# A change to a kernel

A Trainium2 kernel in Tile. Each change is traced through the code before it is run; then its result is given, and at the end why.

## The inputs

From the reference program:

~~~python
kernel_name = 'mk_adaln_ffn_d2_seqx_r4_0cfc04'
~~~

The reference program's inputs, by name, type and shape:

~~~text
x: float32 [128, 64, 512]
cond_2048: float32 [128, 512]
L0_cond_W_ih: float32 [512, 1536]
L0_cond_W_hh: float32 [512, 1536]
L0_cond_b_ih: float32 [1536]
L0_cond_b_hh: float32 [1536]
L0_ffn_weight: float32 [512, 512]
L0_ffn_bias: float32 [512]
L1_cond_b: float32 [512]
L1_ffn_gate_w: float32 [64, 512]
L1_ffn_w_gate: float32 [64, 512, 352]
L1_ffn_w_up: float32 [64, 512, 352]
L1_ffn_w_down: float32 [64, 352, 512]
L1_ffn_sw_gate: float32 [512, 704]
L1_ffn_sw_up: float32 [512, 704]
L1_ffn_sw_down: float32 [704, 512]
~~~

## The kernel

This version passes the check below. Parts that the changes do not touch are left out, as marked.

~~~python
from contextlib import ExitStack, nullcontext
import concourse.bass as bass
import concourse.tile as tile
from concourse import mybir
from concourse.masks import make_identity
from concourse._compat import with_exitstack
F32 = mybir.dt.float32
BF16 = mybir.dt.bfloat16
I32 = mybir.dt.int32
U8 = mybir.dt.uint8
F32R = mybir.dt.float32r
AF = mybir.ActivationFunctionType
ALU = mybir.AluOpType
AX = mybir.AxisListType
PSUM = bass.MemoryType.PSUM
DRAM = bass.MemoryType.DRAM
P = 128
B = 128
T = 64
D = 512
KD = D // P
NE = 64
TOPK = 6
CAP = 64
EI = 352
SI = 704
NT = B * T
NPAD = 64
TW = D + NE
DS = 16
NSL = D // 2 // DS
EPS = 1e-10
def expert_chunks():
    return [(c * P, min(P, EI - c * P)) for c in range((EI + P - 1) // P)]
# ... lines 35 to 57 left out
):
    nc = tc.nc
    dram = ctx.enter_context(tc.tile_pool(name="dram", bufs=1, space=DRAM))
    x1c = dram.tile([2 * NSL, T, B, DS], F32, name="x1c")
    tab = dram.tile([NT + NPAD, TW], F32, name="tab")
    tzd = dram.tile([2 * NSL, 2, T, DS, T // 2], F32, name="tzd")
    xts = dram.tile([T // 2, P, D], F32, name="xts")
    const = ctx.enter_context(tc.tile_pool(name="const", bufs=1))
    ident = const.tile([P, P], F32, name="ident")
    make_identity(nc, ident)
    before = const.tile([P, P], BF16, name="before")
# ... lines 69 to 78 left out
    ci = const.tile([P, 1], I32, name="ci")
    nc.gpsimd.iota(ci, pattern=[[0, 1]], base=0, channel_multiplier=1)
    c2i = const.tile([P, CAP], I32, name="c2i")
    nc.gpsimd.iota(c2i, pattern=[[2, CAP]], base=0, channel_multiplier=0)
    def load_rows(dst, src):
        return nc.sync.dma_start(out=dst, in_=src.rearrange("(k p) n -> p k n", p=P))
    conv = ExitStack()
    tzs, xcs = [], []
    cb = conv.enter_context(
        tc.tile_pool(name="cb", bufs=1, side="right", reuse_waits="tile")
    ).tile([P, D], F32, name="cb")
    def conv_buffers(i):
        cv = conv.enter_context(
            tc.tile_pool(name=f"cv{i}", bufs=1, side="right", reuse_waits="tile")
        )
        tz = cv.tile([P, 2, 2, DS, T // 2], F32, name=f"tz{i}")
        tzs.append(tz)
        xcs.append(cv.tile([P, B, DS], F32, name=f"xc{i}"))
    def clear(i):
        nc.gpsimd.memset(tzs[i], 0.0)
    NCB = 4
# ... lines 100 to 102 left out
    out_t = out[0:NT, :].rearrange("(b t) d -> t b d", t=T)
    HALVES = [(0, T // 2), (1, 0)]
    def toeplitz(q):
# ... lines 106 to 117 left out
        )
    def load_toeplitz(sl):
        for hf in range(2):
            for u, s0 in HALVES:
                (nc.sync if sl < NCB else nc.gpsimd).dma_start(
                    out=tzs[sl % NCB][2 * s0 + hf :: 2, hf, u], in_=tzd[2 * sl + hf, u, s0:]
                )
    def load_steps(sl, steps):
        for hf in range(2):
            nc.sync.dma_start(
                out=xcs[sl % NCB][2 * steps.start + hf : 2 * steps.stop : 2],
                in_=x1c[2 * sl + hf, steps],
            )
    TAIL = 2
    def load_piece(sl):
        load_toeplitz(sl)
        load_steps(sl, slice(0, T))
    LAST = 16
    grouped = []
    def conv_group(sl, g, ps):
        ps = ps.rearrange("p (j h t) -> p j h t", j=4, h=2)
        for j in range(4):
# ... lines 140 to 150 left out
    HK = KD // 2
    HD = D // 2
    gis_ = ExitStack()
    ps_gi = gis_.enter_context(tc.tile_pool(name="ps_gi", bufs=1, space=PSUM))
    with (
        tc.tile_pool(name="io0", bufs=3) as io0,
        tc.tile_pool(name="xp", bufs=2) as xpp,
        tc.tile_pool(name="gi", bufs=9) as gip,
        tc.tile_pool(name="gt", bufs=2) as gtp,
        tc.tile_pool(name="el0", bufs=2) as el0,
        tc.tile_pool(name="w0", bufs=1) as w0,
        tc.tile_pool(name="ps_gh", bufs=1, space=PSUM) as ps_gh,
        tc.tile_pool(name="ps_f", bufs=1, space=PSUM) as ps_f,
    ):
        xps, xns = {}, {}
        def load_pair(t, queue=nc.gpsimd):
            xp = xpp.tile([P, 2, KD, B], F32, name="xp")
            queue.dma_start(out=xp, in_=xT[t : t + 2].rearrange("t p k b -> p t k b"))
            xps[t] = xp
        def load_x(t):
            xn = io0.tile([P, D], F32, name="xn")
            (nc.sync if t < 3 else nc.gpsimd).dma_start(out=xn, in_=x[:, t, :])
            xns[t] = xn
        xps[0] = xpp.tile([P, 2, KD, B], F32, name="xp")
        h = el0.tile([P, D], F32, name="h")
        whh = [w0.tile([P, KD, D], F32, name=f"whh{c}") for c in range(3)]
        sgn = w0.tile([P, KD, D], F32R, name="sgn")
        bhn = w0.tile([P, D], F32, name="bhn")
        fb = w0.tile([P, D], F32, name="fb")
        scale = w0.tile([P, 1], F32, name="scale")
        zrow = w0.tile([NPAD, TW], F32, name="zrow")
        ones = w0.tile([P, P], F32, name="ones")
        part = w0.tile([P, T], F32, name="part")
        total = w0.tile([P, 1], F32, name="total")
        half = w0.tile([P, 1], F32, name="half")
        nhalf = w0.tile([P, 1], F32, name="nhalf")
        wi_ = ExitStack()
        wi = wi_.enter_context(tc.tile_pool(name="wi", bufs=1))
        bi = wi.tile([P, 3 * D], F32, name="bi")
        wih = [
            [wi.tile([P, HK, D], F32, name=f"wih{c}{k}") for k in range(2)] if c else
            [[wi.tile([P, HK, HD], F32, name=f"wih0{k}{n}") for n in range(2)] for k in range(2)]
            for c in range(3)
        ]
        def block(c, k, n):
            return wih[c][k][:, :, n * HD : (n + 1) * HD] if c else wih[c][k][n]
        xc0 = xcs[0].rearrange("p b e -> p (b e)")
        cols = [slice(c * D, (c + 1) * D) for c in range(3)]
        def repeated(dst, row):
            nc.sync.dma_start(out=dst, in_=row.partition_broadcast(P))
        def load_block(k, n):
            load_rows(wih[0][k][n], w_ih[k * HD : (k + 1) * HD, n * HD : (n + 1) * HD])
        def load_half(c, k):
            load_rows(wih[c][k], w_ih[k * HD : (k + 1) * HD, cols[c]])
# ... lines 205 to 217 left out
        for c in (0, 2, 1):
            repeated(bi[:, cols[c]], b_ih[cols[c]])
            if c != 2:
                bh[c] = el0.tile([P, D], F32, name="r")
# ... lines 222 to 236 left out
        ps = ps_f.tile([P, D], F32, name="psf")
# ... lines 238 to 240 left out
        def prepare(c):
            w11, w12, w21, w22 = (block(c, k, n) for k in range(2) for n in range(2))
            t1, t2, t4 = (wi.tile([P, HK, HD], F32, name=f"t{n}{c}") for n in (1, 2, 4))
            in_order(nc.vector.tensor_sub, t1, w12, w11)
            in_order(nc.vector.tensor_sub, t2, w22, t1)
            in_order(nc.vector.tensor_sub, w12, w22, w12)
            in_order(nc.vector.tensor_sub, t4, w21, t2)
            wsum[c] = {1: w11, 2: w21, 3: w22, 4: t4, 5: t1, 6: t2, 7: w12}
        summed, chain = [], []
        def in_order(op, *operands):
            with tc.issue_after(summed[-1].ins) if summed else nullcontext():
                summed.append(op(*operands))
        def first_biases(t):
            for c in (0, 2, 1):
                b = bi[:, cols[c]]
                if t == 0 and c in bh:
                    in_order(nc.vector.tensor_add, b, b, bh[c])
                in_order(nc.vector.tensor_add, gis[t, c], gis[t, c], b)
        def first_products(c, xp):
            for t in range(2):
                gis[t, c] = gip.tile([P, 2, HD], F32, name="gi").rearrange("p h d -> p (h d)")
            accs = {}
            for k in range(2):
                for n in range(2):
                    for t in range(2):
                        if k == 0:
                            accs[t, n] = ps_gi.tile(
# ... lines 268 to 284 left out
        def pair_operands(t):
            xp = xps.pop(t)
            x11, x12 = xp[:, 0, :HK], xp[:, 0, HK:]
            x21, x22 = xp[:, 1, :HK], xp[:, 1, HK:]
            s = xpp.tile([P, 3, HK, B], F32, name="xs")
            s1, s2, s4 = s[:, 0], s[:, 1], s[:, 2]
            engine = nc.gpsimd
            engine.tensor_add(s1, x21, x22)
            engine.tensor_sub(s2, s1, x11)
            engine.tensor_sub(x21, x11, x21)
            engine.tensor_sub(s4, x12, s2)
            return {1: x11, 2: x12, 3: s4, 4: x22, 5: s1, 6: s2, 7: x21}
        class Chunk:
            def __init__(self, t, c, ops):
                self.c, self.ops, self.ws = c, ops, wsum[c]
                self.g = [gip.tile([P, 2, HD], F32, name="gi") for _ in range(2)]
                gis[t, c], gis[t + 1, c] = (g.rearrange("p h d -> p (h d)") for g in self.g)
                self.ps = {}
            def product(self, n):
# ... lines 304 to 312 left out
                if first:
                    self.ps[name] = ps_gi.tile([P, D], F32, name=name)[:, :HD]
# ... lines 315 to 327 left out
                both = ps.unsqueeze(1).to_broadcast([P, 2, HD])
                b = bi[:, cols[self.c]].rearrange("p (h d) -> p h d", h=2)
                if n == 1:
                    self.p1 = gtp.tile([P, 2, HD], F32, name="p1")
                    add(self.p1, both, b)
                elif n == 6:
                    self.u2 = gtp.tile([P, 2, HD], F32, name="u2")
                    add(self.u2, both, self.p1)
                elif n == 7:
                    self.u3 = gtp.tile([P, HD], F32, name="u3")
# ... lines 338 to 346 left out
        def input_gates():
            prev = None
            xp = xps.pop(0)
            for c in (0, 2, 1):
# ... lines 351 to 358 left out
            for t in range(2, T, 2):
                ops = pair_operands(t)
                for c in (0, 2, 1):
                    cur = Chunk(t, c, ops)
                    for n in (1, 6, 7, 3, 2, 4, 5):
                        which = prev if n == 3 else cur
                        if which:
                            which.product(n)
                            yield
                    prev = cur
            prev.product(3)
            yield
        def turned_up(src):
            ps = ps_f.tile([P, D], F32, name="psf").rearrange("p (k b) -> p k b", k=KD)
            for k in range(KD):
                nc.tensor.transpose(ps[:, k, :], src[:, k * P : (k + 1) * P], ident)
            return ps
        def transposed(src):
            ps = turned_up(src)
            hT = el0.tile([P, KD, B], F32, name="hT")
            nc.scalar.copy(hT, ps)
            return hT
        def parts(hT):
            hi = el0.tile([P, KD, B], F32R, name="hhi")
            nc.scalar.copy(hi, hT)
            lo = el0.tile([P, KD, B], F32R, name="hlo")
            nc.vector.tensor_sub(lo, hT, hi)
            return hi, lo
        def ffn(t, pieces, i=None):
            xn = xns.pop(t)
            if t < 3:
                with tc.issue_after(i.ins):
                    nc.vector.tensor_add(xn, xn, fb)
            else:
                nc.gpsimd.tensor_add(xn, xn, fb)
            ps = ps_f.tile([P, D], F32, name="psf")
            for i, piece in enumerate(pieces):
                for k in range(KD):
                    nc.tensor.matmul(
                        ps,
                        piece[:, k, :],
                        sgn[:, k, :],
                        start=(i == 0 and k == 0),
                        stop=(i == 1 and k == KD - 1),
                    )
            if t < T - TAIL:
                x1 = io0.tile([P, D], F32, name="x1")
# ... lines 406 to 408 left out
            if t < T - TAIL:
                nc.sync.dma_start(
                    out=x1c[:, T - 1 - t, :, :].rearrange("q b e -> b q e"),
                    in_=x1.rearrange("b (q e) -> b q e", e=DS),
                )
            if t == T - 1 - TAIL:
                for sl in range(2):
                    load_steps(sl, slice(0, LAST))
                for sl in range(2, NCB):
                    load_piece(sl)
            (nc.gpsimd if t >= T - TAIL else nc.sync).dma_start(out=out_t[t], in_=x1)
            if t == T - 1 - LAST:
                for sl in range(2):
                    load_toeplitz(sl)
                    load_steps(sl, slice(LAST, T))
        stream = input_gates()
        load_x(0)
# ... lines 426 to 430 left out
        def ternary():
            for k in range(KD):
                with tc.issue_after(chain[-1].ins):
                    nc.vector.tensor_reduce(
                        part[:, k * T // KD : (k + 1) * T // KD],
# ... lines 436 to 442 left out
            ps_s = ps_f.tile([P, D], F32, name="psf")
            nc.tensor.matmul(ps_s[:, 0:1], ones, total, start=True, stop=True)
            nc.vector.tensor_scalar(scale, ps_s[:, 0:1], 1.0 / (D * D), None, ALU.mult)
            nc.vector.tensor_scalar(half, scale, EPS, 0.5, ALU.add, ALU.mult)
            nc.vector.tensor_scalar(nhalf, half, -1.0, None, ALU.mult)
            for k in range(KD):
                yield
                neg = el0.tile([P, D], F32, name="z")
                nc.vector.tensor_scalar(neg, wf[:, k, :], nhalf, None, ALU.is_lt)
                nc.vector.scalar_tensor_tensor(sgn[:, k, :], wf[:, k, :], half, neg, ALU.is_gt, ALU.subtract)
        for t in range(T):
            if t + 1 < T:
                load_x(t + 1)
            if t % 2 == 0 and 4 <= t + 4 < T:
                load_pair(t + 4)
            if t == 1:
                clear(0)
                clear(1)
            if 2 <= t < 2 * NSL + 2:
                toeplitz(t - 2)
            if t == T - TAIL:
# ... lines 464 to 467 left out
                tail = conv.enter_context(
                    tc.tile_pool(name="tail", bufs=1, side="right", reuse_waits="tile")
                )
                xl = tail.tile([P, TAIL, D], F32, name="xl")
                tap = tail.tile([P, TAIL, D], F32, name="tap")
                for j in range(TAIL):
                    nc.gpsimd.dma_start(out=tap[:, j], in_=cond[B - 1 - j].partition_broadcast(P))
                last += [xl, tap]
            ps_g = []
            for c in (0, 2, 1):
                ps = ps_gh.tile([P, D], F32, name=f"psgh{c}")
# ... lines 479 to 484 left out
            r = el0.tile([P, D], F32, name="r")
# ... lines 486 to 492 left out
            elif t == 1:
                for _ in range(3):
                    next(signs, None)
            n = el0.tile([P, D], F32, name="n")
            nc.vector.tensor_add(n, ps_n, bhn)
# ... lines 498 to 500 left out
            z = el0.tile([P, D], F32, name="z")
            nc.vector.tensor_add(z, ps_z, gis.pop((t, 1)))
            nc.scalar.activation(z, z, AF.Sigmoid)
            h_new = el0.tile([P, D], F32, name="h")
# ... lines 505 to 509 left out
            for j in range(11 - t % 2):
                next(stream, None)
                if t == 0 and j in (0, 4, 8):
                    next(signs)
            h = h_new
# ... lines 515 to 517 left out
        early = [
            conv_group(0, g, ps_gi.tile([P, D], F32, name=f"ps{n}")) for g, n in enumerate("xyw")
        ]
        with tc.issue_after(grouped[-1].ins):
            turned = turned_up(h)
        early.append(conv_group(0, 3, ps_gi.tile([P, D], F32, name="psz")))
        pieces = parts(turned)
        with tc.issue_after(grouped[-1].ins):
            ffn(T - 1, pieces)
    TH = T // 2
    cum = ctx.enter_context(tc.tile_pool(name="cum", bufs=1)).tile([P, T, NE], U8, name="cum")
    first = ExitStack()
    hids = []
    for h_ in (1, 0):
        hids.insert(
            0,
            first.enter_context(tc.tile_pool(name=f"hid{h_}", bufs=1)).tile(
                [P, TH, D], F32, name=f"hid{h_}"
            ),
        )
    def hid(t):
        return hids[t // TH][:, t % TH, :]
    xl, tap = last
    def tail_products():
        nc.vector.tensor_mul(tap[:, 1], tap[:, 1], xl[:, 0])
        nc.vector.tensor_tensor(
            xl, xl, tap[:, 0].unsqueeze(1).to_broadcast([P, TAIL, D]), ALU.mult
        )
        nc.vector.tensor_add(xl[:, 1], xl[:, 1], tap[:, 1])
    copy = conv.enter_context(tc.tile_pool(name="copy", bufs=1)).tile([P, 4, 2 * DS], F32, name="copy")
    def store_first(d, rows=None):
        for t in range(4):
            nc.gpsimd.dma_start(
                out=tab_t[t, :, d], in_=hid(t)[:, d] if rows is None else rows[:, t]
            )
    cb_h = cb.rearrange("p (q h d) -> p q h d", h=2, d=DS)
    with tc.tile_pool(name="ps_c", bufs=4, space=PSUM) as ps_c:
        for sl in range(NSL):
            if sl >= NCB:
                load_piece(sl)
            if sl == NSL - 1:
                store_first(slice(0, 2 * DS * (NSL - 2)))
                store_first(slice(2 * DS * (NSL - 2), 2 * DS * (NSL - 1)))
            for g in range(DS // 4):
                if early:
                    ps = early.pop(0)
                else:
                    ps = conv_group(sl, g, ps_c.tile([P, D], F32, name="psc"))
                d = slice(g * 4, g * 4 + 4)
                for th in range(2):
                    nc.vector.tensor_tensor(
                        hids[th][:, :, 2 * DS * sl : 2 * DS * (sl + 1)].rearrange(
                            "p t (h d) -> p t h d", h=2
                        )[:, :, :, d],
                        ps[:, :, :, th * TH : (th + 1) * TH].rearrange("p j h t -> p t h j"),
                        cb_h[:, sl, :, d].unsqueeze(1).to_broadcast([P, TH, 2, 4]),
                        ALU.add,
                    )
            if sl >= NCB:
                if sl == NCB:
                    tail_products()
                d = slice(0 if sl == NCB else 2 * DS * sl, 2 * DS * (sl + 1))
                nc.vector.tensor_add(
                    hids[1][:, TH - TAIL :, d], hids[1][:, TH - TAIL :, d], xl[:, :, d]
                )
            if sl == NSL - 1:
                nc.scalar.copy(copy, hids[0][:, :4, D - 2 * DS :])
                store_first(slice(D - 2 * DS, D), copy)
    conv.close()
    gis_.close()
    w1 = ctx.enter_context(tc.tile_pool(name="w1", bufs=1, side="right", reuse_waits="tile"))
    sh = ctx.enter_context(tc.tile_pool(name="sh", bufs=1, side="right"))
    shu = ctx.enter_context(tc.tile_pool(name="shu", bufs=2, side="right"))
    ps_gu = ctx.enter_context(tc.tile_pool(name="ps_gu", bufs=1, space=PSUM))
    ps_y = ctx.enter_context(tc.tile_pool(name="ps_y", bufs=2, space=PSUM))
    full = SI // P
    rest = SI - full * P
    swd = w1.tile([P, full, D], F32, name="swd")
    st4 = w1.tile([P, HK, full * P], F32, name="st4")
    st2 = w1.tile([P, HK, full * P], F32, name="st2")
    st1 = w1.tile([P, HK, full * P], F32, name="st1")
    gw = w1.tile([P, KD, NE], F32, name="gw")
    load_rows(gw, gateT)
    swr = w1.tile([P, KD, 2, rest], F32, name="swr")
    load_rows(swr[:, :, 0, :], sw_gate[:, full * P :])
    load_rows(swr[:, :, 1, :], sw_up[:, full * P :])
    swg = w1.tile([P, KD, full * P], F32, name="swg")
    load_rows(swg, sw_gate[:, : full * P])
    swu = w1.tile([P, KD, full * P], F32, name="swu")
    loaded = load_rows(swu, sw_up[:, : full * P])
    swdr = w1.tile([P, D], F32, name="swdr")
    sws = {1: swg[:, :HK], 2: swg[:, HK:], 3: swu[:, HK:], 4: st4, 5: st1, 6: st2, 7: swu[:, :HK]}
    def prepare_shared(c):
        w11, w12, w21, w22, t4, t1, t2 = (
            w[:, :, c * P : (c + 1) * P]
            for w in (sws[1], sws[7], sws[2], sws[3], st4, st1, st2)
        )
        nc.vector.tensor_sub(t1, w12, w11)
        nc.vector.tensor_sub(t2, w22, t1)
        nc.vector.tensor_sub(w12, w22, w12)
        return nc.vector.tensor_sub(t4, w21, t2)
    NB = 4
    marks = []
    products = []
    def behind(instructions, when=True):
        return tc.issue_after(instructions[-1].ins) if when and instructions else nullcontext()
    NI = T // NB
    QT = NB // 2 * P
    xrows = {}
    def rows_of(i):
        if i in xrows:
            return xrows[i]
        return hids[i * NB // TH][:, i * NB % TH : i * NB % TH + NB, :]
    def winograd(n, accs, lhs, rhs, k0=0):
        name = {1: "x", 2: "x", 6: "y", 7: "w", 4: "w", 5: "z", 3: "z"}[n]
        first = n in (1, 6, 7, 5)
        if first:
            accs[name] = (
                ps_y.tile([P, D], F32, name="y")
                if n == 6
                else ps_gu.tile([P, D], F32, name=f"ps{name}")
            )[:, :QT]
        ps = accs[name]
        for k in range(HK):
            r = rhs(k)
            i = nc.tensor.matmul(
                ps.rearrange("p (j b) -> p j b", b=P) if len(r.shape) == 3 else ps,
                lhs(k),
                r,
                start=(first and k == 0),
                stop=(k == HK - 1),
                skip_group_check=not first,
            )
        products.append(i)
        return ps
    add, mul = nc.vector.tensor_add, nc.vector.tensor_mul
    class Block:
        def __init__(self, c, ops, aT):
            self.c, self.ops, self.aT, self.accs = c, ops, aT[:, c], {}
        def product(self, n):
            ps = winograd(
                n,
                self.accs,
                lambda k: sws[n][:, k, self.c * P : (self.c + 1) * P],
                lambda k: self.ops[n][:, k],
            )
            one, two = self.aT[:, :QT], self.aT[:, QT:]
            if n == 1:
                self.u2 = shu.tile([P, QT], F32, name="u2")
                nc.scalar.copy(self.u2, ps)
            elif n == 6:
                add(self.u2, self.u2, ps)
            elif n == 7:
                self.u3 = sh.tile([P, QT], F32, name="u3")
                self.summed = add(self.u3, ps, self.u2)
            elif n == 5:
                add(two, ps, self.u3)
                mul(two, two, self.g2)
            elif n == 2:
                self.g1 = sh.tile([P, QT], F32, name="g1")
                nc.scalar.activation(self.g1, ps, AF.Silu)
            elif n == 4:
                self.g2 = sh.tile([P, QT], F32, name="g2")
# ... lines 681 to 685 left out
    PLAIN = 2
    sds, downs = {}, []
    def prepare_down():
        t = sh.tile([P, 3 * D], F32, name="space")
        t1, t2, t4 = (
            t[:, n * D : (n + 1) * D].rearrange("p (k d) -> p k d", k=HK) for n in range(3)
        )
        w11, w12 = swd[:, :HK, :HD], swd[:, :HK, HD:]
        w21, w22 = swd[:, HK : 2 * HK, :HD], swd[:, HK : 2 * HK, HD:]
        nc.vector.tensor_sub(t1, w12, w11)
        nc.vector.tensor_sub(t2, w22, t1)
        nc.vector.tensor_sub(w12, w22, w12)
        nc.vector.tensor_sub(t4, w21, t2)
        sds.update({1: w11, 2: w21, 3: w22, 4: t4, 5: t1, 6: t2, 7: w12})
    class Down:
        def __init__(self, p, aT, aTr, space):
            self.p, self.aT, self.aTr, self.accs = p, aT, aTr, {}
            self.steps = [slice(p * QT + j * P, p * QT + (j + 1) * P) for j in range(2)]
            s1, s2 = (
                space[:, (6 + n) * QT : (7 + n) * QT].rearrange("p (k b) -> p k b", k=HK)
                for n in range(2)
            )
            x11, x12 = (aT[:, h_ * HK : (h_ + 1) * HK, self.steps[0]] for h_ in range(2))
            x21, x22 = (aT[:, h_ * HK : (h_ + 1) * HK, self.steps[1]] for h_ in range(2))
            add(s1, x21, x22)
            nc.vector.tensor_sub(s2, s1, x11)
# ... lines 712 to 714 left out
        def last_sum(self):
            s4 = sh.tile([P, QT], F32, name="g1").rearrange("p (k b) -> p k b", k=HK)
            nc.vector.tensor_sub(s4, self.x12, self.ops[6])
            self.ops[3] = s4
        def product(self, n):
            ps = winograd(
                n, self.accs, lambda k: self.ops[n][:, k], lambda k: sds[n][:, k]
            )
            if n == 1:
                self.u2 = shu.tile([P, QT], F32, name="u2")
                nc.scalar.copy(self.u2, ps)
                add(self.u2, self.u2, self.accs["y"])
            elif n == 7:
                self.u3 = sh.tile([P, QT], F32, name="u3")
                add(self.u3, ps, self.u2)
            elif n == 5:
                self.v = sh.tile([P, QT], F32, name="g2")
                downs.append(add(self.v, ps, self.u3))
        def block(self, name):
            if name == "v":
                self.accs["v"] = ps_y.tile([P, D], F32, name="y")[:, :QT]
            j, half_ = self.places[name]
            nc.tensor.matmul(
                self.accs[name],
                self.aT[:, full - 1, self.steps[j]],
                swd[:, full - 1, half_ * HD : (half_ + 1) * HD],
                start=(name == "v"),
                stop=False,
                skip_group_check=name != "v",
            )
        places = {"x": (0, 0), "v": (1, 1), "z": (0, 1), "w": (1, 0)}
        def finish(self, rows, sums):
            for name in ("x", "v", "z", "w"):
                j, half_ = self.places[name]
                part = slice(j * rest, (j + 1) * rest)
                nc.tensor.matmul(
                    self.accs[name],
                    self.aTr[part, self.p],
                    swdr[part, half_ * HD : (half_ + 1) * HD],
                    start=False,
                    stop=True,
                    skip_group_check=name != "v",
                )
            for name, more in (("x", None), ("v", self.v), ("z", self.u2), ("w", self.u2)):
                j, half_ = self.places[name]
                cols = slice(half_ * HD, (half_ + 1) * HD)
                dst = rows[:, 2 * self.p + j, cols]
                if sums is not None:
                    old = sums[:, 2 * self.p + j, cols]
                    if more is not None:
                        add(old, old, more)
                    add(old, self.accs[name], old)
                elif more is None:
                    nc.scalar.copy(dst, self.accs[name])
                else:
                    add(dst, self.accs[name], more)
    def sums_space(i):
        if i < PLAIN:
            return sh.tile([P, 3 * D], F32, name="space")
        if i < NI // 2:
            return rows_of(i - 2).rearrange("p j d -> p (j d)")
        return esp.tile([P, 4 * D], F32, name="es")
    def shared(i, sums=None):
        rows = rows_of(i).rearrange("p j (k b) -> p k j b", k=KD)
        x11, x12 = rows[:, :HK, :2], rows[:, HK:, :2]
        x21, x22 = rows[:, :HK, 2:], rows[:, HK:, 2:]
        space = sums_space(i)
        s = space[:, : 3 * D].rearrange("p (n k j b) -> p n k j b", n=3, k=HK, j=2)
        s1, s2, s4 = s[:, 0], s[:, 1], s[:, 2]
        with behind(marks if i == 0 else downs):
            nc.vector.tensor_add(s1, x21, x22)
        marks.append(nc.vector.tensor_sub(s2, s1, x11))
        if i == PLAIN:
            prepare_down()
        gu = ps_y.tile([P, D], F32, name="y")
# ... lines 790 to 797 left out
        aT = sh.tile([P, full, NB * P], F32, name="aT")
        sg = aT[rest:, full - 1]
        nc.scalar.activation(sg, gu[:rest], AF.Silu)
        aTr = sh.tile([P, 2, P], F32, name="aTr")
        def rest_values():
            for j in range(2):
                part = slice(j * rest, (j + 1) * rest)
                a, b = (
                    v.rearrange("n (p j b) -> n p j b", p=2, j=2)[:, :, j] for v in (sg, gu[rest:])
                )
                mul(aTr[part], a, b)
# ... lines 809 to 811 left out
        yield
        prev = None
        for c in range(full):
            cur = Block(c, ops, aT)
            for n in (1, 6, 7, 3, 2, 4, 5):
                which = prev if n == 3 else cur
                if which:
                    with behind(products, i == 0 and c < 2):
                        which.product(n)
                    yield
                if n == 7 and c == 0:
                    with tc.issue_after(cur.summed.ins):
                        rest_values()
                if n == 7 and i == 0 and c + 1 < full:
                    prepare_shared(c + 1)
            prev = cur
        if i >= PLAIN:
            after = Down(0, aT, aTr, space)
        prev.product(3)
        yield
        if i < PLAIN:
            for p in range(2):
                ys = [
                    ps_y.tile([P, D], F32, name="y")
                    if p == 0
                    else ps_gu.tile([P, D], F32, name=f"ps{'wz'[j]}")
                    for j in range(2)
                ]
                for cs in (range(full - 1), range(full - 1, full)):
                    for j in range(2):
                        for c in cs:
# ... lines 843 to 850 left out
                for j in range(2):
                    part = slice(j * rest, (j + 1) * rest)
                    nc.tensor.matmul(ys[j], aTr[part, p], swdr[part], start=False, stop=True)
                for j in range(2):
                    nc.scalar.copy(hid(i * NB + 2 * p + j), ys[j])
        else:
            for p in range(2):
# ... lines 858 to 869 left out
                    after = Down(1, aT, aTr, space)
                yield
                down.product(3)
                for name in ("x", "w", "z"):
                    down.block(name)
                down.finish(rows_of(i), sums)
                if sums is not None:
                    for t in range(i * NB + 2 * p, i * NB + 2 * p + 2):
                        nc.sync.dma_start(out=out_t[t], in_=sums[:, t % NB])
                yield
    PIECES = 7 * full + 9
    def add_shared(i):
        for t in range(i * NB, i * NB + NB):
            nc.gpsimd.dma_start(out=out_t[t], in_=rows_of(i)[:, t % NB], accum_op=ALU.add)
    with (
        tc.tile_pool(name="sm", bufs=1) as sm,
        tc.tile_pool(name="ps_t1", bufs=2, space=PSUM) as ps_t1,
        tc.tile_pool(name="ps_l", bufs=1, space=PSUM) as ps_l,
    ):
        sc = sm.tile([P, NB, NE + 2], F32, name="sc")
        nc.gpsimd.memset(sc[:, :, NE:], -1.0)
        def turn(t):
            if t in (2, 3):
                ps = ps_y.tile([P, D], F32, name="y")
            else:
                ps = ps_t1.tile([P, D], F32, name="pst1")
            ps = ps.rearrange("p (k b) -> p k b", k=KD)
            for k in range(KD):
                last = nc.tensor.transpose(ps[:, k, :], hid(t)[:, k * P : (k + 1) * P], ident)
            return ps, last
        def route(its, turned={}):
            for i in its:
                for t in range(i * NB, i * NB + NB):
                    ps = turned[t] if t in turned else turn(t)[0]
                    with behind(marks, t in turned):
                        copied = nc.vector.tensor_copy(
                            hid(t).rearrange("p (k b) -> p k b", k=KD), ps
                        )
                    if t == NB - 1:
                        marks.append(copied)
                    if t >= TH:
                        nc.sync.dma_start(out=xts[t - TH], in_=hid(t))
                    yield
            lg = ps_l.tile([P, 2, 2, P], F32, name="lg")
            for n, i in enumerate(its):
                for k in range(KD):
                    for h_ in range(2):
                        nc.tensor.matmul(
                            lg[h_ * NE : (h_ + 1) * NE, n],
                            gw[:, k, :],
                            rows_of(i)[:, 2 * h_ : 2 * h_ + 2, k * P : (k + 1) * P],
                            start=(k == 0),
                            stop=(k == KD - 1),
                        )
            def logits(n):
                ls = sh.tile([P, QT], F32, name="g2").rearrange("p (j b) -> p j b", j=2)
                nc.scalar.copy(ls, lg[:, n])
                return ls
            ls = logits(0)
            yield
            for n, i in enumerate(its):
                if len(its) == 1:
                    lgT = ps_l.tile([P, 2, 2, P], F32, name="lg")[:, 0]
                else:
                    lgT = ps_t1.tile([P, D], F32, name="pst1")[:, :QT].rearrange(
# ... lines 935 to 939 left out
                nmax = sm.tile([P, NB], F32, name="nmax")
                nc.vector.tensor_reduce(nmax, lgT, AX.X, ALU.max)
                scn = sc[:, :, :NE]
                nc.vector.tensor_tensor(
                    scn, lgT, nmax.unsqueeze(2).to_broadcast([P, NB, NE]), ALU.subtract
                )
                nc.scalar.activation(scn, scn, AF.Exp)
                yield
                ssum = sm.tile([P, NB], F32, name="ssum")
                nc.vector.tensor_reduce(ssum, scn, AX.X, ALU.add)
                nc.vector.reciprocal(ssum, ssum)
                nc.vector.tensor_tensor(
                    scn, scn, ssum.unsqueeze(2).to_broadcast([P, NB, NE]), ALU.mult
                )
                yield
                top = sm.tile([P, NB, 8], F32, name="top")
                rep = sm.tile([P, NB, NE + 2], F32, name="rep")
                for a in range(2):
                    nc.sync.dma_start(
                        out=tab_t[i * NB + 2 * a : i * NB + 2 * a + 2, :, D:].rearrange(
                            "t b e -> b t e"
                        ),
                        in_=sc[:, a::2, :NE],
                    )
                for r in range(NB):
                    nc.vector.max(top[:, r], sc[:, r, :NE])
                nc.vector.memset(top[:, :, TOPK:], -1.0)
                if n + 1 < len(its):
                    ls = logits(n + 1)
                yield
                for j in range(NB):
                    t, r = i * NB + j, 2 * (j % 2) + j // 2
                    nc.vector.match_replace(rep[:, r], top[:, r], sc[:, r], -5.0)
                    if t == 0:
                        nc.vector.tensor_scalar(
                            cum[:, t, :], rep[:, r, :NE], -5.0, None, ALU.is_equal
                        )
                    else:
# ... lines 978 to 987 left out
        def put_rows(i):
            if i < NI:
                with tc.issue_after(loaded.ins):
                    for t in range(i * NB, i * NB + NB):
                        (nc.gpsimd if i == 1 else nc.sync).dma_start(
                            out=tab_t[t, :, :D], in_=hid(t)
                        )
        for i in range(1, 3):
            put_rows(i)
        load_rows(swd, sw_down[: full * P, :])
        for j in range(2):
            nc.sync.dma_start(out=swdr[j * rest : (j + 1) * rest, :], in_=sw_down[full * P :, :])
        ahead = route([0])
        for _ in range(NB):
            next(ahead)
        with tc.issue_after(marks[-1].ins):
            marks.append(prepare_shared(0))
        second = {}
        for t in (NB, NB + 1):
            second[t], last = turn(t)
        with tc.issue_after(last.ins):
            next(ahead)
        for i in range(NI // 2):
            put_rows(2 * i + 3)
            put_rows(2 * i + 4)
            def routing():
                if i == 0:
                    yield from ahead
                its = [r for r in (2 * i + 1, 2 * i + 2) if r < NI]
                yield from route(its, second if i == 0 else {})
            routing_ = routing()
            done = 0
            for n, _ in enumerate(shared(i)):
                if done * PIECES <= n * 20:
                    with behind(products or marks, i == 0):
                        next(routing_, None)
                    done += 1
            for _ in routing_:
                pass
            add_shared(i)
    first.close()
    slots = ctx.enter_context(tc.tile_pool(name="slots", bufs=1, reuse_waits="tile"))
    xrp = []
    def row_buffer(side):
        xrp.append(
            ctx.enter_context(
                tc.tile_pool(name=f"xr{len(xrp)}", bufs=1, side=side, reuse_waits="tile")
            )
        )
    def load_xrows(i):
        if i < NI:
            xrows[i] = xrp[i % 2].tile([P, NB, D], F32, name="xr")
            nc.sync.dma_start(
                out=xrows[i], in_=xts[i * NB - TH : (i + 1) * NB - TH].rearrange("t p d -> p t d")
            )
    row_buffer("left")
    load_xrows(NI // 2)
    esp = ctx.enter_context(tc.tile_pool(name="es", bufs=1, reuse_waits="tile"))
    wexs = []
    def expert_buffers(side):
        wexs.append(
            ctx.enter_context(
                tc.tile_pool(name=f"wex{len(wexs)}", bufs=1, side=side, reuse_waits="tile")
            )
        )
# ... lines 1053 to 1058 left out
    def load_gate_up(q):
        if q < NE // 2:
            for e in (2 * q, 2 * q + 1):
                wg = wexs[e % 4].tile([P, KD, EI], F32, name="wg")
                load_rows(wg, w_gate[e])
                wu = wexs[e % 4].tile([P, KD, EI], F32, name="wu")
                load_rows(wu, w_up[e])
                weights[e] = [wg, wu]
    def load_down(q):
        if q < NE // 2:
            for e in (2 * q, 2 * q + 1):
                wd = wexs[e % 4].tile([P, len(ech), D], F32, name="wd")
                load_rows(wd[:, :efull, :], w_down[e, : efull * P, :])
                nc.sync.dma_start(out=wd[:n_last, efull, :], in_=w_down[e, efull * P :, :])
                weights[e].append(wd)
    weights = {}
    for q in range(2):
        load_gate_up(q)
        load_down(q)
    load_xrows(NI // 2 + 1)
    NPAIR = NE // 2
    QB = 7
    NB_ = (NPAIR + QB - 1) // QB
    W = T + 3
    idxp = slots.tile([P, NPAIR], I32, name="idxp")
    idxo = slots.tile([CAP, NPAIR], I32, name="idxo")
    with (
        tc.tile_pool(name="cnt", bufs=1, reuse_waits="tile") as cn,
        tc.tile_pool(name="oh", bufs=2, reuse_waits="tile") as ohp,
        tc.tile_pool(name="le", bufs=2, reuse_waits="tile") as lep,
        tc.tile_pool(name="ps_b", bufs=1, space=PSUM) as ps_bp,
        tc.tile_pool(name="ps_n", bufs=2, space=PSUM) as ps_n,
    ):
        def span(g):
            return g * QB, min(QB, NPAIR - g * QB)
        def count_slots():
            bf = cn.tile([P, 1], F32, name="bf")
            nc.vector.tensor_copy(bf, ci)
            cf = cn.tile([P, 1], F32, name="cf")
            nc.vector.tensor_copy(cf, bf)
            nc.vector.tensor_scalar(cf[CAP:], cf[CAP:], float(CAP), None, ALU.subtract)
            c2 = cn.tile([P, CAP], BF16, name="c2")
            nc.vector.tensor_copy(c2, c2i)
            nrow = cn.tile([P, NE], BF16, name="nrow")
            nc.vector.tensor_copy(nrow, cum[:, T - 1, :])
            ps_b = ps_bp.tile([P, NE], F32, name="psb")
            nc.tensor.matmul(ps_b, before, nrow, start=True, stop=True)
            carry = cn.tile([P, NE], BF16, name="carry")
            nc.vector.tensor_scalar(carry, ps_b, float(CAP + 1), None, ALU.min)
            shift = cn.tile([P, NE], F32, name="shift")
            nc.vector.scalar_tensor_tensor(shift, carry, -2.0, nrow, ALU.mult, ALU.subtract)
            shiftb = cn.tile([P, NE], BF16, name="shiftb")
            nc.vector.tensor_scalar(shiftb, shift, 1.0, None, ALU.add)
            pos = cn.tile([P, W, NE], BF16, name="pos")
# ... lines 1113 to 1119 left out
            cnt = cn.tile([P, NPAIR], F32, name="cnt")
            row = cn.tile([P, NPAIR], F32, name="row")
            one = cn.tile([P, NPAIR], F32, name="one")
            def mark(g):
# ... lines 1124 to 1126 left out
                far = ohp.tile([P, 2 * QB, CAP], BF16, name="far")
# ... lines 1128 to 1133 left out
                inrow = ohp.tile([P, 2 * QB, CAP], BF16, name="inrow")
# ... lines 1135 to 1144 left out
            for g in range(NB_):
                q0, nq = span(g)
                inrow = marks.pop(g)
                found = ps_n.tile([P, QB, W], F32, name="found")
# ... lines 1149 to 1157 left out
                thr = lep.tile([P, QB], F32, name="thr")
# ... lines 1159 to 1161 left out
                le = lep.tile([P, QB, T], F32, name="le")
# ... lines 1163 to 1175 left out
            past = cn.tile([P, 1], F32, name="past")
# ... lines 1177 to 1190 left out
    gat = ctx.enter_context(tc.tile_pool(name="gat", bufs=3, reuse_waits="tile"))
    ex = ctx.enter_context(tc.tile_pool(name="ex", bufs=2, reuse_waits="tile"))
    ps_e = ctx.enter_context(tc.tile_pool(name="ps_e", bufs=1, space=PSUM))
    def gather(q):
        rows = gat.tile([P, TW], F32, name="rows")
        nc.gpsimd.indirect_dma_start(
            out=rows,
            out_offset=None,
            in_=tab,
            in_offset=bass.IndirectOffsetOnAxis(ap=idxp[:, q : q + 1], axis=0),
        )
        return rows
    halves = [slice(j * CAP, (j + 1) * CAP) for j in range(2)]
    gathered = {0: gather(0), 1: gather(1)}
    class Pair:
        def __init__(self, q):
            self.q = q
        def inputs(self):
# ... lines 1209 to 1211 left out
            ps = ps_e.tile([P, D], F32, name="py").rearrange("p (k b) -> p k b", k=KD)
            for k in range(KD):
                nc.tensor.transpose(ps[:, k, :], rows[:, k * P : (k + 1) * P], ident)
            self.xeT = ex.tile([P, KD, P], F32, name="xeT")
            i = nc.vector.tensor_copy(self.xeT, ps)
            self.rw = ex.tile([P, 1], F32, name="rw")
# ... lines 1218 to 1222 left out
        def gate_up(self):
# ... lines 1224 to 1226 left out
            pg = ps_e.tile([P, EI], F32, name="pg")
            pu = ps_e.tile([P, EI], F32, name="pu")
# ... lines 1229 to 1238 left out
            self.a = a = ex.tile([P, EI], F32, name="a")
            nc.scalar.activation(a, pg, AF.Silu)
            nc.vector.scalar_tensor_tensor(a, a, self.rw, pu, ALU.mult, ALU.mult)
        def turn(self):
            load_gate_up(self.q + 2)
            ps = ps_e.tile([P, D], F32, name="py").rearrange("p (k b) -> p k b", k=KD)
            for c, (i0, n) in enumerate(ech):
                nc.tensor.transpose(ps[:n, c, :], self.a[:, i0 : i0 + n], ident)
            self.aeT = aeT = ex.tile([P, len(ech), P], F32, name="aeT")
            nc.vector.tensor_copy(aeT[:, :efull, :], ps[:, :efull, :])
            nc.vector.tensor_copy(aeT[:n_last, efull, :], ps[:n_last, efull, :])
        def down(self):
            q = self.q
            py = ps_e.tile([P, D], F32, name="py")
# ... lines 1253 to 1262 left out
            ys = ex.tile([P, D], F32, name="ys")
# ... lines 1264 to 1274 left out
    EPIECES = 3 * NPAIR + 1
# ... lines 1276 to 1292 left out
    SPREAD = 23
    slot = due = 0
    for i in range(NI // 2 + 1, NI):
        n = i - NI // 2 - 1
        sums = None
        if i == NI - 1:
            sums = xrp[(i + 1) % 2].tile([P, NB, D], F32, name="xr")
# ... lines 1300 to 1310 left out
def kernel(**inputs):
# ... lines 1312 to 1314 left out
    def arr(a):
        return np.ascontiguousarray(np.asarray(a))
# ... lines 1317 to 1320 left out
    ins = {
        "x": arr(x),
        "xT": arr(x.transpose(1, 2, 0).reshape(T, KD, P, B).transpose(0, 2, 1, 3)),
        "cond": arr(cond),
        "taps": taps,
        "w_ih": arr(inputs["L0_cond_W_ih"]),
# ... lines 1327 to 1342 left out
    for name, a in ins.items():
        arrays[f"in_{name}_dram"] = a
        args.append(
            nc.dram_tensor(
# ... lines 1347 to 1349 left out
    args.append(nc.dram_tensor("out_0_dram", (NT + NPAD, D), F32, kind="ExternalOutput").ap())
# ... lines 1351 to 1355 left out
~~~

## The check

Each version is built for the chip and then run in the instruction-level simulator with its race detector on. The run must end, and the outputs must be finite and agree with the reference within bounds. A version can fail by a data race, a semaphore race, a deadlock, NaN or inf, wrong values, a read of memory that it has not written, or a refusal by the build. The simulator fills memory that was never written with NaN and refuses most reads of bytes that still belong to an earlier tile. Tile gives a tile its slot at its first write; tiles of one tag take their slots in the order in which the code first writes them, while other ready work may be reordered; a deadlock over slots is found when the kernel is built.

## Change 1, to the kernel above

~~~diff
--- before.py
+++ after.py
@@ -544,7 +544,7 @@
             xl, xl, tap[:, 0].unsqueeze(1).to_broadcast([P, TAIL, D]), ALU.mult
         )
         nc.vector.tensor_add(xl[:, 1], xl[:, 1], tap[:, 1])
-    copy = conv.enter_context(tc.tile_pool(name="copy", bufs=1)).tile([P, 4, 2 * DS], F32, name="copy")
+    copy = tap[:, 0, : 16 * DS].rearrange("p (t d) -> p t d", t=4)
     def store_first(d, rows=None):
         for t in range(4):
             nc.gpsimd.dma_start(
@@ -556,8 +556,7 @@
             if sl >= NCB:
                 load_piece(sl)
             if sl == NSL - 1:
-                store_first(slice(0, 2 * DS * (NSL - 2)))
-                store_first(slice(2 * DS * (NSL - 2), 2 * DS * (NSL - 1)))
+                store_first(slice(0, D - 4 * DS))
             for g in range(DS // 4):
                 if early:
                     ps = early.pop(0)
@@ -580,9 +579,11 @@
                 nc.vector.tensor_add(
                     hids[1][:, TH - TAIL :, d], hids[1][:, TH - TAIL :, d], xl[:, :, d]
                 )
-            if sl == NSL - 1:
-                nc.scalar.copy(copy, hids[0][:, :4, D - 2 * DS :])
-                store_first(slice(D - 2 * DS, D), copy)
+            for n in range(2):
+                if sl == NSL - 2 + n:
+                    d = slice(2 * DS * sl, 2 * DS * (sl + 1))
+                    nc.scalar.copy(copy[:, :, n * 2 * DS : (n + 1) * 2 * DS], hids[0][:, :4, d])
+        store_first(slice(D - 4 * DS, D), copy)
     conv.close()
     gis_.close()
     w1 = ctx.enter_context(tc.tile_pool(name="w1", bufs=1, side="right", reuse_waits="tile"))
@@ -596,22 +597,31 @@
     st4 = w1.tile([P, HK, full * P], F32, name="st4")
     st2 = w1.tile([P, HK, full * P], F32, name="st2")
     st1 = w1.tile([P, HK, full * P], F32, name="st1")
+    swg, swu = [None, None], [None, None]
+    others = slice(P, full * P)
+    for sw in (swg, swu):
+        sw[1] = w1.tile([P, KD, (full - 1) * P], F32, name="sw")
     gw = w1.tile([P, KD, NE], F32, name="gw")
     load_rows(gw, gateT)
     swr = w1.tile([P, KD, 2, rest], F32, name="swr")
     load_rows(swr[:, :, 0, :], sw_gate[:, full * P :])
     load_rows(swr[:, :, 1, :], sw_up[:, full * P :])
-    swg = w1.tile([P, KD, full * P], F32, name="swg")
-    load_rows(swg, sw_gate[:, : full * P])
-    swu = w1.tile([P, KD, full * P], F32, name="swu")
-    loaded = load_rows(swu, sw_up[:, : full * P])
+    for sw, src in ((swg, sw_gate), (swu, sw_up)):
+        sw[0] = w1.tile([P, KD, P], F32, name="sw")
+        load_rows(sw[0], src[:, :P])
+    for sw, src in ((swg, sw_gate), (swu, sw_up)):
+        loaded = load_rows(sw[1], src[:, others])
     swdr = w1.tile([P, D], F32, name="swdr")
-    sws = {1: swg[:, :HK], 2: swg[:, HK:], 3: swu[:, HK:], 4: st4, 5: st1, 6: st2, 7: swu[:, :HK]}
+    sums_ = {4: st4, 5: st1, 6: st2}
+    blocks = {1: (swg, 0), 2: (swg, 1), 3: (swu, 1), 7: (swu, 0)}
+    def weights_of(n, c):
+        if n in sums_:
+            return sums_[n][:, :, c * P : (c + 1) * P]
+        sw, h_ = blocks[n]
+        at = max(c - 1, 0) * P
+        return sw[min(c, 1)][:, h_ * HK : (h_ + 1) * HK, at : at + P]
     def prepare_shared(c):
-        w11, w12, w21, w22, t4, t1, t2 = (
-            w[:, :, c * P : (c + 1) * P]
-            for w in (sws[1], sws[7], sws[2], sws[3], st4, st1, st2)
-        )
+        w11, w12, w21, w22, t4, t1, t2 = (weights_of(n, c) for n in (1, 7, 2, 3, 4, 5, 6))
         nc.vector.tensor_sub(t1, w12, w11)
         nc.vector.tensor_sub(t2, w22, t1)
         nc.vector.tensor_sub(w12, w22, w12)
@@ -658,7 +668,7 @@
             ps = winograd(
                 n,
                 self.accs,
-                lambda k: sws[n][:, k, self.c * P : (self.c + 1) * P],
+                lambda k: weights_of(n, self.c)[:, k],
                 lambda k: self.ops[n][:, k],
             )
             one, two = self.aT[:, :QT], self.aT[:, QT:]
@@ -764,6 +774,8 @@
                     if more is not None:
                         add(old, old, more)
                     add(old, self.accs[name], old)
+                    if self.p == 1:
+                        nc.sync.dma_start(out=out_t[(NI - 1) * NB + 2 + j, :, cols], in_=old)
                 elif more is None:
                     nc.scalar.copy(dst, self.accs[name])
                 else:
@@ -823,7 +835,8 @@
                     with tc.issue_after(cur.summed.ins):
                         rest_values()
                 if n == 7 and i == 0 and c + 1 < full:
-                    prepare_shared(c + 1)
+                    with tc.issue_after(cur.summed.ins):
+                        prepare_shared(c + 1)
             prev = cur
         if i >= PLAIN:
             after = Down(0, aT, aTr, space)
@@ -873,7 +886,7 @@
                 for name in ("x", "w", "z"):
                     down.block(name)
                 down.finish(rows_of(i), sums)
-                if sums is not None:
+                if sums is not None and p == 0:
                     for t in range(i * NB + 2 * p, i * NB + 2 * p + 2):
                         nc.sync.dma_start(out=out_t[t], in_=sums[:, t % NB])
                 yield
~~~

### Trace

1. The hunks, in order.
 - `copy` becomes a view of `tap[:, 0, : 16 * DS]`, shape [P, 4, 64]. The own tile and pool are gone.
 - At `sl == NSL - 1` one `store_first(slice(0, D - 4 * DS))` replaces two calls.
 - The copies now run at `sl` 14 and 15, each into 32 columns of `copy`. The last `store_first` comes after the loop.
 - In `w1`, `swg` and `swu` become lists of two tiles each. All four are named `"sw"`: two of [P, KD, 512] and two of [P, KD, 128].
 - The loads are split into chunk 0 and the others. `weights_of` replaces `sws` in `prepare_shared` and in `Block.product`.
 - `finish` stores to `out_t` per quarter when `self.p == 1`.
 - `prepare_shared(c + 1)` gets `issue_after(cur.summed.ins)`.
 - The store in `shared` is limited to `p == 0`.

2. The view. `DS = 16`, so `16 * DS = 256` columns, and `t=4` gives d = 64. `tap[:, 0]` has 512 columns, so the view fits. Does any reader of `tap` come after the overwrite? `tail_products()` runs at `sl == NCB`, which is 4, and it reads both `tap[:, 1]` and `tap[:, 0]`. The first scalar copy into `copy` is at `sl = 14`. Tile records the write-after-read on the same tile. `tail` sits in `conv`, and `conv.close()` follows the last `store_first`, so the tile is live throughout. This closes.

3. Columns of the table. `NSL = 512 // 2 // 16 = 16`. At `sl = 15`, before its groups, `slice(0, 448)` is stored.
 - `sl = 0` writes columns 0:32, `sl = 7` writes 224:256, `sl = 13` writes 416:448. Everything in 0:448 has been written by then.
 - At `sl = 14`, n = 0, `d = slice(448, 480)` goes to `copy[:, :, 0:32]`.
 - At `sl = 15`, n = 1, 480:512 goes to `copy[:, :, 32:64]`.
 - `store_first(slice(448, 512), copy)` reads `rows[:, t]`, [P, 64], and its destination has 64 columns.
 The tail addition touches only `hids[1]`, so rows 0 to 3 are final when copied. ScalarE reading and writing SBUF in fp32 is legal. Coverage is complete and disjoint.

4. Indices of `weights_of`. `full = 704 // 128 = 5`.
 - c = 0: `sw[0]`, `at = 0`, 128 columns of 128.
 - c = 2: `sw[1]`, `at = 128`, which is source column 128 + 128 = 256, equal to c * P.
 - c = 4: `at = 384`, ending at 512, the tile's width.
 - The halves are 1 → gate low, 2 → gate high, 3 → up high, 7 → up low, as in the old `sws`. The order (1, 7, 2, 3, 4, 5, 6) unpacks to w11, w12, w21, w22, t4, t1, t2, also as before.
 The arithmetic is right, provided that the four tiles exist at the same time.

5. Do the four tiles have four slots? The pool is `tc.tile_pool(name="w1", bufs=1, ...)`. Tiles of one tag share `bufs` slots. What serves as the tag when only `name` is given?
 - The kernel's own code settles this. `ps_gh.tile([P, D], F32, name=f"psgh{c}")` is assigned to the one variable `ps` for three gates in a `bufs=1` pool and relies on distinct names.
 - `wih` builds its tiles in one comprehension with distinct `name` strings in a `bufs=1` pool.
 - Conversely, `ps_y.tile(..., name="y")` is called under many variables and expects two rotating slots, and `wg` recurs with one name in each `wexs` pool.
 Hence the name is the tag. All four `"sw"` tiles share one slot, sized to the largest, 4 * 512 * 4 = 8192 bytes per partition.

6. Order of first writes. The `tile()` calls take no slot. The writes are:
 - A: `load_rows(sw[0], src[:, :P])` for `sw_gate`, tile `swg[0]`.
 - B: the same for `sw_up`, tile `swu[0]`.
 - C: `load_rows(sw[1], src[:, others])`, tile `swg[1]`.
 - D: the same, tile `swu[1]`.
 With one slot, A takes it. B must wait until every access to `swg[0]` has ended.

7. Who accesses `swg[0]`? `prepare_shared(0)` starts with `nc.vector.tensor_sub(t1, w12, w11)`, where w11 is `swg[0][:, :HK]` and w12 is `swu[0][:, :HK]`. That instruction is an accessor of `swg[0]` and also reads what B loads. B waits for the release of `swg[0]`, the release waits for this subtraction, and the subtraction waits for B. The cycle holds on every schedule, because it consists only of data and slot dependencies.

8. Could a release come earlier and break the cycle? `swg[0]` is also the stationary operand of products 1 and 2 of chunk 0 in `shared(0)`, and `swu[0]` that of products 3 and 7. Both stay in use together, so the release of `swg[0]` lies even later. `reuse_waits="tile"` is on the pool in the passing code too. Whatever it does for reused space, it cannot give a second slot to a tag whose `bufs` is 1. The same holds for `swg[1]` and `swu[1]` in `prepare_shared(1)`. The finding stands: the slot cannot be granted.

9. `put_rows` uses `tc.issue_after(loaded.ins)`, with `loaded` being load D, so the table stores would also queue behind a load that can never start. This is an effect of the same fault.

10. Output stores. `NI = 16`, so `(NI - 1) * NB + 2 + j` is 62 + j. `finish` visits x (0,0), v (1,1), z (0,1), w (1,0), which covers both halves of both steps. `p == 0` keeps the stores for t = 60 and 61. Each `old` is final after `add(old, self.accs[name], old)`, and Tile orders the DMA after that add. This closes.

11. `issue_after(cur.summed.ins)`: `summed` is set in the n == 7 branch of the same chunk, before its use. The addition needs only the weights of chunk c, and `prepare_shared(c + 1)` is on VectorE as well. The edge points forward and adds no cycle.

12. Space: `w1` shrinks, 8192 bytes for `"sw"` against 20480 for the two old tiles, so no refusal for lack of space is met first. Shapes and dtypes of the new operands are ordinary. Parts of `route` and `shared` are left out, but the cycle rests on printed lines only.

13. Weighing: the conv, output and ordering changes hold. The one fault is four simultaneously needed tiles under one tag in a `bufs=1` pool. It is certain, and it should be met when the kernel is built, before any value or race could be seen. The forecast is a deadlock over the slot of `"sw"`, with the load of `swu[0]` waiting for `swg[0]`.

Verdict before the run: it deadlocks (chance of passing: 3 in 100).

### Result

The version deadlocked.

~~~text
DeadlockException: Deadlock detected!
Tile sw_7973 (needed by I-7974, InstDMACopy from kernel.py::84) is waiting for a slot of tag 'sw' (without tag= or offset=, a tile's tag is its name) of pool 'w1' (bufs=1); all of that tag's slots are held by sw_7971.
If the tiles on a line above must be live at the same time, raise bufs= for their tag or give some of them another tag.
  line 1364, in kernel: with tile.TileContext(nc) as tc:
~~~

## Trying a fix

Steps 5 to 7 found it: `sw_7971` is `swg[0]`, which holds the only slot of tag `sw` in pool `w1` (bufs=1), and `sw_7973` is `swu[0]`, whose load I-7974 waits for that slot. The repair must give all four tiles names of their own.

~~~diff
--- before.py
+++ after.py
@@ -600,6 +600,6 @@
     swg, swu = [None, None], [None, None]
     others = slice(P, full * P)
-    for sw in (swg, swu):
-        sw[1] = w1.tile([P, KD, (full - 1) * P], F32, name="sw")
+    for sw, kind in ((swg, "g"), (swu, "u")):
+        sw[1] = w1.tile([P, KD, (full - 1) * P], F32, name=f"sw{kind}1")
     gw = w1.tile([P, KD, NE], F32, name="gw")
     load_rows(gw, gateT)
@@ -607,6 +607,6 @@
     load_rows(swr[:, :, 0, :], sw_gate[:, full * P :])
     load_rows(swr[:, :, 1, :], sw_up[:, full * P :])
-    for sw, src in ((swg, sw_gate), (swu, sw_up)):
-        sw[0] = w1.tile([P, KD, P], F32, name="sw")
+    for sw, src, kind in ((swg, sw_gate, "g"), (swu, sw_up, "u")):
+        sw[0] = w1.tile([P, KD, P], F32, name=f"sw{kind}0")
         load_rows(sw[0], src[:, :P])
     for sw, src in ((swg, sw_gate), (swu, sw_up)):
~~~

With tags `swg0`, `swu0`, `swg1` and `swu1`, no load waits for another weight tile's slot, so the cycle is gone. The four tiles take 2 * 8192 + 2 * 2048 = 20480 bytes per partition, exactly what `swg` and `swu` took before the change. The remaining risk is a second fault behind the first, in the reuse of the right side's space or in the new ordering edge, since the build stopped early. Both look sound, so a pass is likely. Chance of passing: 88 in 100.

The patched version passed the check.

The run confirms that the slot cycle is gone and that the whole kernel passes in the simulator; it was not run on a chip. The patch cures the fault, adds no order and gives up no part of the change. The cause says the repair "must give all four tiles names of their own", which is too strict: the message also allows distinct tags or a larger `bufs`. No hunk of the change was tested alone.

## Why change 1 failed

The deciding rule is printed in the message: without `tag=` or `offset=`, a tile's tag is its name, and tiles of one tag share that tag's `bufs` slots, here the one slot of `w1` (bufs=1). Before the change, the two weight tiles were named `swg` and `swu`, so each had a slot of its own in `w1` and neither load waited for the other.

On a chip. The build stops while the instructions are being ordered, so no program exists and nothing reaches a chip.

The trace in hindsight. Steps 5 to 7 decided it, and they hold. The message confirms the tag rule that step 5 inferred.

Step 9 is false in part: "the table stores would also queue behind a load". `put_rows(1)` issues from `nc.gpsimd`, while `loaded` is an `nc.sync` load, and `issue_after` adds its edge only to instructions on that same engine. Those four stores get no edge; the sync ones do.

Step 10 did not see the left-out lines around `down`. The patched version passed with the new `copy` view, the indices of `weights_of`, the split stores and the added `issue_after` all in place, so none of them made the check fail in the simulator.

To carry over. Where several tiles of one pool are needed at the same time, as when one tile is split into several made in a loop, check that each has its own tag (its name, where neither `tag=` nor `offset=` is given), or that `bufs` covers those that share one: here one name, used in two loops, left one slot for four tiles needed together.
